# A change to a kernel

A Trainium2 kernel in raw Bass. Each change is traced through the code before it is run; then its result is given, and at the end why.

## The inputs

From the reference program:

~~~python
kernel_name = 'mk_gnn_preln_d1_gnn_r32_5e6e5a'
_drawn_inputs = setup_inputs
def setup_inputs(seed: int=0):
    np.random.seed(seed)
    _w = jnp.asarray
    def _rec_inputs():
        import jax
        import jax.numpy as jnp
        _gk = jax.random.key(seed)
        x = -0.0003713 + 1 * jax.random.normal(jax.random.fold_in(_gk, 1), (50000, 256), jnp.float32)
        src = jax.random.randint(jax.random.fold_in(_gk, 2), (25000,), 0, 50000, jnp.int32)
        dst = jnp.minimum((50000 * jax.random.uniform(jax.random.fold_in(_gk, 3), (25000,)) ** 2.0).astype(jnp.int32), 49999)
        _o = jnp.argsort(dst, stable=True)
        src = src[_o]
        dst = dst[_o]
        edge_attr_256 = -6.47781e-05 + 0.999943 * jax.random.normal(jax.random.fold_in(_gk, 12), (25000, 256), jnp.float32)
        return (x, src, dst, edge_attr_256)
    x, src, dst, edge_attr_256 = _rec_inputs()
    def _L0_gnn_setup():
        import jax, jax.numpy as jnp
        import numpy as np
        N_NODES = 50000
        N_EDGES = 25000
        DIM2 = 256
        N_TYPES = 256
        N_HEADS = 4
        TEMP = 1.0
        key = jax.random.key(seed)
        ks = jax.random.split(key, 8)
        src_embedding = jax.random.normal(ks[0], (N_NODES, DIM2), jnp.float32)
        edge_embedding = jax.random.normal(ks[1], (N_EDGES, DIM2), jnp.float32)
        src_idx = jax.random.randint(ks[2], (N_EDGES,), 0, N_NODES)
        dst_idx = jax.random.randint(ks[3], (N_EDGES,), 0, N_NODES)
        W_fc = jax.random.normal(ks[4], (N_TYPES, DIM2), jnp.float32) / np.sqrt(DIM2)
        b_fc = jnp.zeros((N_TYPES,), jnp.float32)
        Q = jax.random.normal(ks[5], (N_HEADS, N_TYPES), jnp.float32) / np.sqrt(N_TYPES)
        Wg = jax.random.normal(ks[6], (N_HEADS, N_TYPES), jnp.float32) / np.sqrt(N_TYPES)
        bg = jnp.zeros((N_HEADS,), jnp.float32)
        return {'src_embedding': src_embedding, 'edge_embedding': edge_embedding, 'W_fc': W_fc, 'b_fc': b_fc, 'Q': Q, 'Wg': Wg, 'bg': bg, 'src_idx': src_idx, 'dst_idx': dst_idx}
    _L0_gnn_all = _L0_gnn_setup()
    _L0_gnn_in = {k: v for k, v in _L0_gnn_all.items() if k in ('W_fc', 'b_fc', 'Q', 'Wg', 'bg')}
    del _L0_gnn_all
    return {'x': x, 'src': src, 'dst': dst, 'edge_attr_256': edge_attr_256, 'L0_gnn_W_fc': _L0_gnn_in['W_fc'], 'L0_gnn_b_fc': _L0_gnn_in['b_fc'], 'L0_gnn_Q': _L0_gnn_in['Q'], 'L0_gnn_Wg': _L0_gnn_in['Wg'], 'L0_gnn_bg': _L0_gnn_in['bg']}
def setup_inputs(seed=0):
    import zlib
    import numpy as np
    out = dict(_drawn_inputs(seed))
    spreads = {'L0_gnn_b_fc': (0.0, 0.737), 'L0_gnn_bg': (0.0, 0.8)}
    factors = {'L0_gnn_Q': 6.237, 'L0_gnn_Wg': 8.0}
    for name, (base, spread) in spreads.items():
        noise = np.random.default_rng([zlib.crc32(name.encode()), seed]).standard_normal(out[name].shape)
        drawn = base * np.exp(spread * noise) if base else spread * noise
        out[name] = jnp.asarray(drawn.astype(out[name].dtype))
    for name, factor in factors.items():
        out[name] = (out[name] * factor).astype(out[name].dtype)
    return out
~~~

## The kernel

This version passes the check below. Parts that the changes do not touch are left out, as marked.

~~~python
from contextlib import ExitStack
import concourse.bass as bass
from concourse import mybir
F32 = mybir.dt.float32
I32 = mybir.dt.int32
ALU = mybir.AluOpType
ACT = mybir.ActivationFunctionType
AX = mybir.AxisListType
P = 128
BIG = 1.0e30
LN_EPS = 1e-5
BODY = 16
ADD_LAG, TURN_LAG, RELU_LAG, MUL_LAG, OUT_LAG = 1, 2, 3, 4, 6
def gnn_layer(nc, x, src, dst, edge_attr, w_fc, b_fc, q_w, g_w, b_g, out):
    N, D = x.shape
    E = src.shape[0]
    T = w_fc.shape[0]
    H = q_w.shape[0]
    K = 2 * H
    C = 2 * H + 1
    KD, KT = D // P, T // P
    TILES = -(-E // P)
    LAST = E - (TILES - 1) * P
    BLK = -(-TILES // P)
    TP = BLK * P
    NODES = -(-N // P)
    NP1 = NODES + 1
    PAD = 1 << 16
    SHIFT = P.bit_length() - 1
    NT = T + K
    RING = 124
    QUADS = -(-TILES // 4)
    STAGE = 8
    SPILL = TILES - RING - STAGE
    BEHIND = 12
    AHEAD_OF_PE = 36
    FIRST = 8
    TAIL = 16
    PARTS, PART = 4, 147
    COLS = PARTS * PART
    COUNT_ROW = 96
    TURNS_IN = (0, 1, 6)
    assert RING % 4 == 0 and SPILL % STAGE == 0 and SPILL <= RING and TILES % 4 == 0
    LN_GROUPS = ([(t, 1) for t in (0, 1)] + [(t, 2) for t in (2, 4, 6)] + [(t, 4) for t in range(8, TILES - 8, 4)]
                 + [(t, 2) for t in range(TILES - 8, TILES - 2, 2)] + [(t, 1) for t in (TILES - 2, TILES - 1)])
    LN_GROUP_OF = [g for g, (t0, n) in enumerate(LN_GROUPS) for _ in range(n)]
    MEASURED_IN = ([-3, -2, -1, -1, 0, 1, 2, 3, 4, 4, 5, 5] + [t - 6 for t in range(12, TILES - 8)]
                   + [TILES - 12, TILES - 11] + [t - 4 for t in range(TILES - 6, TILES - 2)]
                   + [t - 3 for t in (TILES - 2, TILES - 1)])
    COLLECTED_IN = [MEASURED_IN[t0 + n - 1] for t0, n in LN_GROUPS]
    assert len(LN_GROUP_OF) == len(MEASURED_IN) == TILES and MEASURED_IN == sorted(MEASURED_IN)
    assert all(c + 2 < t0 + 1 for c, (t0, n) in zip(COLLECTED_IN, LN_GROUPS))
    GROUP = 4
    GROUPS = -(-NODES // GROUP)
    STEPS = TILES + NODES - 1
    AHEAD = 12
    HALF = AHEAD // 2
    TURNS = STEPS // AHEAD
    NEEDS = STEPS // HALF
    WORDS = 2 * HALF
    HALVES = -(-STEPS // HALF)
    THREES = -(-(N // (GROUP * P)) // 3)
    POS = 12
    SLOTS = POS // 4
# ... lines 65 to 67 left out
    FULL = N // (GROUP * P)
    assert GROUPS == FULL + 1 and FULL % 2 == 1
    LAST_WHOLE = (N - FULL * GROUP * P) // P
    XS, YS = 4, 4
    PERIOD = 12
    ROUNDS = FULL // PERIOD
    BY_POOL = (0,)
    assert FULL % 4 == 1 and (FULL - 1) % 4 in BY_POOL
    assert PERIOD % SLOTS == 0 and PERIOD % XS == 0 and LAST_WHOLE == 2 and N % P and FULL % PERIOD == 1
    scratch = nc.dram_tensor("p_spill", [SPILL // 4 * P, 4 * T], F32).ap()
    words_out = nc.dram_tensor("words", [P, 16], I32).ap()
    with ExitStack() as ctx:
        def sb(name, shape, dt=F32):
            return ctx.enter_context(nc.sbuf_tensor(name, shape, dt))
        def sem(name):
            return ctx.enter_context(nc.semaphore(name))
        bank = ctx.enter_context(nc.psum_tensor("bank", [P, 8, 512], F32))
        p_keep = sb("p_keep", [P, RING + STAGE, T])
        arena = sb("arena", [P, 10240])
        logits = sb("logits", [P, TP, K])
        w_all = sb("w_all", [P, KD, NT])
        bias = sb("bias", [P, NT])
        ident = sb("ident", [P, P])
        ones = sb("ones", [P, P])
# ... lines 92 to 94 left out
        dst_f = sb("dst_f", [P, BLK, P])
# ... lines 96 to 104 left out
        column = sb("column", [P, P], I32)
        tab = sb("tab", [P, 48])
        tab_i = sb("tab_i", [P, 48], I32)
        next_i = sb("next_i", [P, BLK, 2], I32)
        next_f = sb("next_f", [P, BLK, 2])
# ... lines 110 to 123 left out
        RW = BLK * P
        o = XS * GROUP * D
        run = arena[:, o:o + C * RW].rearrange("p (k e) -> p k e", k=C); o += C * RW
        tot = arena[:, o:o + C * RW].rearrange("p (k e) -> p k e", k=C); o += C * RW
        joins = arena[:, o:o + RW + 1]; o += RW + 1
        neg = arena[:, o:o + RW + 1]; o += RW + 1
        in_first = arena[:, o:o + RW]; o += RW
        in_last = arena[:, o:o + RW]; o += RW
        end = arena[:, o:o + RW]; o += RW
        def small(base, o, *dims):
            n = 1
            for d in dims:
                n *= d
            flat_ = base[:, o:o + n]
            names = "abcd"[:len(dims)]
            if len(dims) > 1:
                flat_ = flat_.rearrange("p (" + " ".join(names) + ") -> p " + " ".join(names),
                                        **{k: d for k, d in zip(names[1:], dims[1:])})
            return flat_, o + n
        cm, o = small(arena, o, BLK, 2)
        one_node, o = small(arena, o, BLK)
        wc, o = small(arena, o, BLK, 2)
        cneg, o = small(arena, o, BLK, 2)
        wneg, o = small(arena, o, BLK)
        keep_cols, o = small(arena, o, BLK, 2, C)
        far_m, o = small(arena, o, BLK, 2, H)
        m_all, o = small(arena, o, BLK, 2, H)
        ex, o = small(arena, o, BLK, 2, H)
# ... lines 152 to 160 left out
        own, o = small(after_rows, o, BLK, 2, C)
# ... lines 162 to 166 left out
        sel_1 = after_rows[:, 0:BLK * STEPS].rearrange("p (b s) -> p b s", b=BLK)
        assert BLK * STEPS <= H * RW + 2 * (TP + 1)
        spare = spread[:, :, :].rearrange("p k n -> p (k n)")
        w_run = spare[:, 0:H * RW].rearrange("p (k e) -> p k e", k=H)
        keep_neg = spare[0:C, H * RW:H * RW + 2 * TP].rearrange("p (s t) -> p s t", s=2)
        keep_row = wgt[0:C, 0:2 * TP].rearrange("p (s t) -> p s t", s=2)
        xin = arena[:, 0:XS * GROUP * D].rearrange("p (s q d) -> p s q d", s=XS, q=GROUP)
        yout = arena[:, XS * GROUP * D:(XS + YS) * GROUP * D].rearrange("p (s q d) -> p s q d", s=YS, q=GROUP)
# ... lines 175 to 180 left out
        after = tail[:, o:o + BLK * COLS].rearrange("p (b s) -> p b s", b=BLK); o += BLK * COLS
# ... lines 182 to 192 left out
        dst_0 = tab[:, o:o + 1]; o += 1
# ... lines 194 to 218 left out
        table_step, table_summed, rows_copied = sem("table_step"), sem("table_summed"), sem("rows_copied")
        words_stored, words_in = sem("words_stored"), sem("words_in")
        dve_step, pool_step = sem("dve_step"), sem("pool_step")
        gathered = [sem(f"gathered{k}") for k in range(BODY)]
        ea_in = [sem(f"ea_in{k}") for k in range(4)]
        stats_done, mv_done = sem("stats_done"), sem("mv_done")
        std_done, rstd_done, norm_ready = sem("std_done"), sem("rstd_done"), sem("norm_ready")
        ln_done, added, turned, relu_done = sem("ln_done"), sem("added"), sem("turned"), sem("relu_done")
        multiplied, p_out, padded = sem("multiplied"), sem("p_out"), sem("padded")
        spilled = [sem("spilled0"), sem("spilled1")]
        next_in = sem("next_in")
        rows_turned, rows_read = sem("rows_turned"), sem("rows_read")
        keep_ready, keep_turned, keep_set = sem("keep_ready"), sem("keep_turned"), sem("keep_set")
        ends_ready, ends_turned = sem("ends_ready"), sem("ends_turned")
        chain_ready, chain_turned = sem("chain_ready"), sem("chain_turned")
        diff_ready, exp_done = sem("diff_ready"), sem("exp_done")
# ... lines 235 to 242 left out
        def rows_of(t):
            return LAST if t == TILES - 1 else P
        def x_row(t):
            return p_keep[0:rows_of(t), t, :] if t < RING else xg[0:rows_of(t), t % BODY, :]
# ... lines 247 to 253 left out
            def load_ea(quad):
                if quad >= 4:
                    sp.wait_ge(added, 4 * quad - BODY + 4)
                to = ea[:, 4 * (quad % 4):4 * (quad % 4) + 4, :]
                if quad < QUADS - 1:
                    sp.dma_start(to, ea_rows[:, 4 * quad:4 * quad + 4, :]).then_inc(ea_in[quad % 4], 16)
                else:
                    sp.dma_start(to[:, 0:3, :], ea_rows[:, 4 * quad:4 * quad + 3, :]).then_inc(ea_in[quad % 4], 16)
                    sp.dma_start(to[0:LAST, 3, :], edge_attr[(TILES - 1) * P:E, :]).then_inc(ea_in[quad % 4], 16)
            def spill(n4):
                half = (n4 // 4) % 2
                sp.wait_ge(p_out, (RING + n4 + 4) // 2)
                sp.dma_start(scratch[n4 // 4 * P:(n4 // 4 + 1) * P, :],
                             p_keep[:, RING + 4 * half:RING + 4 * half + 4, :].rearrange("p t d -> p (t d)")
                             ).then_inc(spilled[half], 16)
            whole = (TILES - 1) * P
            def load_tiles(tile, dram, e0, done_):
                n = (whole - e0) // P - P
                sp.dma_start(tile[:, 0, :], dram[e0:e0 + P * P].rearrange("(t e) -> t e", e=P)).then_inc(done_, 16)
                sp.dma_start(tile[0:n, 1, :], dram[e0 + P * P:whole].rearrange("(t e) -> t e", e=P)).then_inc(done_, 16)
                sp.dma_start(tile[n:n + 1, 1, 0:LAST], dram[whole:E].rearrange("(t e) -> t e", t=1)).then_inc(done_, 16)
# ... lines 275 to 322 left out
            def reload(quad, half):
                steps = sp.value_load(free_of[:, bass.ds(4 * quad + 3, 1)], min_val=AHEAD + 1, max_val=STEPS + AHEAD)
                sp.wait_ge(stepped, steps)
                sp.dma_start(p_keep[:, bass.ds(4 * quad, 4), :].rearrange("p t d -> p (t d)"),
                             scratch[bass.ds(quad * P, P), :]).then_inc(reloaded[half], 16)
# ... lines 328 to 393 left out
            def normalize(t):
                m, n = t % BODY, rows_of(t)
                act.wait_ge(norm_ready, LN_GROUP_OF[t] + 1)
                if t >= 4:
                    act.wait_ge(turned, t - 4 + 1)
                nc.scalar.activation(u[0:n, t % 4, :], x_row(t), ACT.Relu, bias=negmr[0:n, m:m + 1],
                                     scale=rstd[0:n, m:m + 1]).then_inc(ln_done, 1)
            def relu(t):
                n = rows_of(t)
                act.wait_ge(turned, t + 1)
                if t >= 4:
                    act.wait_ge(multiplied, t - 4 + 1)
                nc.scalar.activation(msg_t[:, t % 4, :, 0:n],
                                     bank[:, TURNS_IN[t % len(TURNS_IN)], 0:D].rearrange("p (c e) -> p c e", c=KD)[:, :, 0:n],
                                     ACT.Relu).then_inc(relu_done, 1)
            def root(g):
                (t, n), m = LN_GROUPS[g], LN_GROUPS[g][0] % BODY
                act.wait_ge(mv_done, t + n)
                nc.scalar.activation(rstd[:, m:m + n], mv[:, m:m + n, 1], ACT.Sqrt, bias=eps[:, 0:1]).then_inc(std_done, 1)
# ... lines 413 to 419 left out
            def copy_rows(to, n):
                act.wait_ge(table_summed, n + 2)
                nc.scalar.activation(to, bank[:, 7, 0:to.shape[1]], ACT.Copy).then_inc(rows_copied, 1)
# ... lines 423 to 444 left out
            def load_x(g, slot):
                act.dma_start(xin[:, slot, :, :], x_rows[:, bass.ds(g * GROUP, GROUP), :]).then_inc(x_in[slot], 16)
# ... lines 447 to 461 left out
            def clear(z):
                nc.scalar.activation(bank[:, 2 * z:2 * z + 2, :], zero[:, 0:1].unsqueeze(2).broadcast_to([P, 2, 512]),
                                     ACT.Copy).then_inc(zeroed, 1)
# ... lines 465 to 472 left out
            def load_last_x():
                slot = FULL % XS
                act.dma_start(xin[:, slot, 0:LAST_WHOLE, :],
                              x[FULL * GROUP * P:last_row, :].rearrange("(t p) d -> p t d", p=P)
                              ).then_inc(x_in[slot], 16)
                act.dma_start(xin[0:N % P, slot, LAST_WHOLE, :], x[last_row:N, :]).then_inc(x_in[slot], 16)
            def places(z, n):
                return bank[:, 2 * z:2 * z + 2, :].rearrange("p b (h t) -> p (b h) t", h=2)[:, 0:n, :]
            def sigmoid(g, k, steps):
                act.wait_ge(stepped, steps)
                nc.scalar.activation(yout[:, k % YS, :, :], places(k % SLOTS, GROUP), ACT.Sigmoid).then_inc(sig_done, 1)
            def steps_of(three):
                word = act.value_load(done_of[:, bass.ds(three, 1)], min_val=0, max_val=(1 << 30) - 1)
                return word & 1023, (word >> 10) & 1023, word >> 20
            def store(g, slot):
                act.wait_ge(summed, g + 1)
                act.dma_start(o_rows[:, bass.ds(g * GROUP, GROUP), :], yout[:, slot, :, :]).then_inc(stored[slot], 16)
            def store_last_whole():
                act.wait_ge(last_summed, 1)
                act.dma_start(o_rows[:, (FULL - 1) * GROUP:FULL * GROUP, :], yout[:, (FULL - 1) % YS, :, :]
                              ).then_inc(stored[(FULL - 1) % YS], 16)
# ... lines 494 to 545 left out
        def _(pe):
# ... lines 547 to 583 left out
            def sum_rel(part):
                if part:
                    pe.wait_ge(rows_copied, part)
                else:
                    pe.wait_ge(table_step, 16)
                for b in range(BLK):
                    n = (P, COUNT_ROW + 1)[b]
                    last = nc.tensor.matmul(bank[:, 7, 0:PART], change[0:n, b, :],
                                            after[0:n, b, part * PART:(part + 1) * PART],
                                            start=(b == 0), stop=(b == BLK - 1))
                last.then_inc(table_summed, 1)
            def sum_tiles(half):
                pe.wait_ge(rows_copied, PARTS + half)
                for b in range(BLK):
                    n = rows_in_block[b]
                    last = nc.tensor.matmul(bank[:, 7, 0:2 * PART], ones[0:n, :],
                                            after[0:n, b, half * 2 * PART:(half + 1) * 2 * PART],
                                            start=(b == 0), stop=(b == BLK - 1))
                last.then_inc(table_summed, 1)
            def turn(t):
                n = rows_of(t)
                pe.wait_ge(added, t + 1)
                if t >= len(TURNS_IN):
                    pe.wait_ge(relu_done, t - len(TURNS_IN) + 1)
                for c in range(KD):
                    last = nc.tensor.transpose(bank[:, TURNS_IN[t % len(TURNS_IN)], c * P:c * P + n],
                                               u[0:n, t % 4, c * P:(c + 1) * P], ident[0:n, 0:n])
                last.then_inc(turned, 1)
            def multiply(t):
                n = rows_of(t)
                pe.wait_ge(relu_done, t + 1)
                if t >= 4:
                    pe.wait_ge(p_out, (t - 4) // 2 + 1)
                for c in range(KD):
                    last = nc.tensor.matmul(bank[0:n, 2 + t % 4, 0:NT], msg_t[:, t % 4, c, 0:n], w_all[:, c, :],
                                            start=(c == 0), stop=(c == KD - 1))
                last.then_inc(multiplied, 1)
            pe.wait_ge(idx_ready, 1)
            for k in range(TILES + MUL_LAG):
                if 0 <= k - TURN_LAG < TILES:
                    turn(k - TURN_LAG)
                if k == MUL_LAG:
                    pe.wait_ge(w_ready, 1)
                if 0 <= k - MUL_LAG:
                    multiply(k - MUL_LAG)
# ... lines 629 to 640 left out
                elif k == 52:
                    sum_tiles(1)
            pe.wait_ge(p_out, TILES // 2)
            for k in range(K):
                for b in range(BLK):
                    last = nc.tensor.transpose(bank[:, k // 2, (k % 2) * TP + b * P:(k % 2) * TP + (b + 1) * P],
                                               logits[:, b * P:(b + 1) * P, k], ident[:, :])
                if k % H == H - 1:
                    last.then_inc(rows_turned, 1)
            def turn_ends(cols, m, b0):
                for side in range(2):
                    for b in range(BLK):
                        last = nc.tensor.transpose(bank[0:m, b0, side * TP + b * P:side * TP + (b + 1) * P],
                                                   cols(b, side), ident[:, :])
                return last
            def turn_chain(m, count):
                pe.wait_ge(chain_ready, count)
                for b in range(BLK):
                    for side in range(2):
                        o = 2 * P + (2 * b + side) * C
                        last = nc.tensor.transpose(bank[:, 7, o:o + m], chain[0:m, side, b * P + side:(b + 1) * P + side],
                                                   ident[0:m, 0:m])
                last.then_inc(chain_turned, 1)
            edge_of = lambda b, side: b * P + (P - 1) * side
            pe.wait_ge(keep_ready, 1)
            turn_ends(lambda b, side: keep_cols[:, b, side, :], C, 5).then_inc(keep_turned, 1)
            pe.wait_ge(ends_ready, 1)
            turn_ends(lambda b, side: top[:, :, edge_of(b, side)], H, 6).then_inc(ends_turned, 1)
            turn_chain(H, 1)
            pe.wait_ge(ends_ready, 2)
            turn_ends(lambda b, side: own[:, b, side, :], C, 6).then_inc(ends_turned, 1)
            turn_chain(C, 2)
            pe.wait_ge(c_ready, 1)
            c_of = lambda b: run[:, 8, b * P:(b + 1) * P]
            for n, o, cols in ((7, 2 * P, slice(0, P)), (6, 0, slice(P, STEPS))):
# ... lines 676 to 681 left out
            def steps(half, s0, k0, n, apart=3):
# ... lines 683 to 685 left out
                for k in range(n):
                    if k % apart == 0:
                        pe.wait_ge(spread_ready, s0 + k0 + min(k + apart, n))
                    p_at = nc.s_assert_within(words[k], 0, (RING + STAGE - 1) * T,
                                              skip_runtime_bounds_check_because=bound_by_shape)
                    place = nc.s_assert_within(words[HALF + k], 0, (POS - 1) * T,
                                               skip_runtime_bounds_check_because=bound_by_shape)
                    nc.tensor.matmul(places[:, bass.ds(place, T)], spread[:, k0 + k, :], p_rows[:, bass.ds(p_at, T)],
                                     start=False, stop=True, skip_group_check=True).then_inc(stepped, 1)
            pe.wait_ge(words_in, 64)
            pe.sem_inc(stepped, AHEAD)
            steps(0, 0, 0, HALF, 1)
# ... lines 698 to 705 left out
        def _(dve):
            steps = [0]
            def then(ins):
                steps[0] += 1
                ins.then_inc(dve_step, 1)
                dve.wait_ge(dve_step, steps[0])
            v = nc.vector
            v.memset(src_i, 0).then_inc(pads_set, 1)
            v.memset(dst_i, PAD).then_inc(pads_set, 1)
            v.memset(later_i, PAD).then_inc(pads_set, 1)
            v.memset(next_i[:, :, :], -1).then_inc(pads_set, 1)
            v.memset(words, 0).then_inc(pads_set, 1)
            dve.wait_ge(const_set, 10)
# ... lines 719 to 727 left out
            def finish_weights():
                dve.wait_ge(wq_done, 1)
                v.tensor_copy(w_all[:, :, T:NT], bank[:, 4, 0:KD * K].rearrange("p (c k) -> p c k", c=KD))
                then(v.tensor_copy(bias[:, T:NT], bank[:, 4, KD * K:(KD + 1) * K]))
                v.tensor_tensor(bias[:, T + H:NT], bias[:, T + H:NT], bg_b[:, :], ALU.add).then_inc(w_ready, 1)
            def table_work(k):
# ... lines 734 to 795 left out
                elif k == 33:
                    dve.wait_ge(table_step, 22)
                    v.tensor_scalar(words[0:HALVES, HALF:WORDS], place_nj, float(T), None, ALU.mult).then_inc(table_step, 1)
                elif k == 34:
                    v.tensor_scalar(slot_nj, tile_nj, float(RING), -float(RING), ALU.is_ge, ALU.mult).then_inc(table_step, 1)
# ... lines 801 to 809 left out
                elif k == 38:
                    dve.wait_ge(table_step, 27)
                    v.tensor_scalar(words[0:HALVES, 0:HALF], slot_nj, float(T), None, ALU.mult).then_inc(table_step, 1)
                elif k == 39:
                    v.tensor_copy(need_i, node_nj[:, HALF - 1:HALF]).then_inc(table_step, 1)
                elif k == 40:
                    dve.wait_ge(table_step, 29)
                    v.tensor_scalar(need_i, need_i, 2, None, ALU.arith_shift_right).then_inc(table_step, 1)
                elif k == 41:
                    dve.wait_ge(table_step, 30)
# ... lines 820 to 824 left out
                elif k == 43:
                    dve.wait_ge(table_step, 32)
                    v.tensor_scalar(words[0:HALVES, 12:13], need_n, 257.0, None, ALU.add).then_inc(table_step, 1)
                elif k == 44:
                    v.tensor_tensor(done_k, end_k, over_k, ALU.add).then_inc(table_step, 1)
# ... lines 830 to 833 left out
                elif k == 46:
                    v.tensor_scalar(high_k, done_k[:, 2:3], float(1 << 20), None, ALU.mult).then_inc(table_step, 1)
                elif k == 47:
                    dve.wait_ge(table_step, 35)
# ... lines 838 to 844 left out
                elif k == 50:
                    v.tensor_scalar(words[:, 14:15], step_of[:, 0:1], 1.0 + AHEAD, None, ALU.add).then_inc(table_step, 1)
                elif k == 51:
                    dve.wait_ge(next_in, 80)
                    v.tensor_copy(next_f[:, :, :], next_i[:, :, :])
            def measure(t):
                m, n = t % BODY, rows_of(t)
                dve.wait_ge(gathered[m], 16 * (t // BODY) + 16)
                v.bn_stats(stats[0:n, m, :], x_row(t)).then_inc(stats_done, 1)
            def add_edge(t):
                n, q = rows_of(t), (t // 4) % 4
                dve.wait_ge(ln_done, t + 1)
                dve.wait_ge(ea_in[q], 16 * (t // BODY) + 16 + (16 if t // 4 == QUADS - 1 else 0))
                v.tensor_tensor(u[0:n, t % 4, :], u[0:n, t % 4, :], ea[0:n, t % BODY, :], ALU.add).then_inc(added, 1)
            def evict_two(t):
# ... lines 860 to 866 left out
                if t + 2 < TILES:
# ... lines 868 to 870 left out
                    v.tensor_tensor(p_keep[:, slot:slot + 2, :], bank[:, b:b + 2, 0:T],
                                    bias[:, 0:T].unsqueeze(1).broadcast_to([P, 2, T]), ALU.add).then_inc(p_out, 1)
                else:
                    v.memset(p_keep[:, slot + 1, :], 0.0).then_inc(padded, 1)
# ... lines 875 to 881 left out
            def collect(g):
                t, n = LN_GROUPS[g]
                dve.wait_ge(stats_done, t + n)
                for a in range(t, t + n):
                    rows, m = rows_of(a), a % BODY
                    v.bn_aggr(mv[0:rows, m, :], stats[0:rows, m, :]).then_inc(mv_done, 1)
            def invert(g):
                (t, n), m = LN_GROUPS[g], LN_GROUPS[g][0] % BODY
                dve.wait_ge(std_done, g + 1)
                v.reciprocal(rstd[:, m:m + n], rstd[:, m:m + n]).then_inc(rstd_done, 1)
                dve.wait_ge(rstd_done, g + 1)
                v.scalar_tensor_tensor(negmr[:, m:m + n], mv[:, m:m + n, 0], -1.0, rstd[:, m:m + n],
                                       ALU.mult, ALU.mult).then_inc(norm_ready, 1)
# ... lines 895 to 908 left out
                if k == 0:
                    finish_weights()
                table_work(k)
            dve.wait_ge(turned, TILES)
            dve.wait_ge(multiplied, TILES)
            same, same_next = joins[:, 0:RW], joins[:, 1:RW + 1]
            neg_same, neg_next = neg[:, 0:RW], neg[:, 1:RW + 1]
            per_blk = lambda a: a.rearrange("p (b e) -> p b e", b=BLK)
            row = lambda k: bank[:, k // 2, (k % 2) * RW:(k % 2 + 1) * RW]
            at_ends = lambda a, k: a.rearrange("p k (b e) -> p b e k", b=BLK)[:, :, 0:P:P - 1, 0:k]
            for_b = lambda a: a.unsqueeze(2).broadcast_to([P, BLK, 2])
            for_k = lambda a, k: a.unsqueeze(3).broadcast_to([P, BLK, 2, k])
            swap = lambda a: a[:, :, ::-1, :]
            v.tensor_scalar(bank[:, 7, P:2 * P], column[:, :], dst_0, None, ALU.subtract)
            v.memset(joins[:, 0:RW + 1:P], 0.0)
            then(v.tensor_tensor(per_blk(same)[:, :, 1:P], dst_f[:, :, 1:P], dst_f[:, :, 0:P - 1], ALU.is_equal))
            v.memset(tot[:, 0, :], 1.0)
            v.tensor_scalar(neg, joins, 1.0, BIG, ALU.subtract, ALU.mult)
            v.tensor_tensor(cm, next_f[:, :, :], dst_f[:, :, 0:P:P - 1], ALU.is_equal)
            then(v.tensor_tensor(one_node, dst_f[:, :, 0], dst_f[:, :, P - 1], ALU.is_equal))
            then(v.tensor_tensor(wc, cm, for_b(one_node), ALU.mult))
            v.tensor_copy(keep_cols, for_k(wc, C)).then_inc(keep_ready, 1)
            dve.wait_ge(rows_turned, 1)
            for n in range(H):
                ins = v.tensor_tensor_scan(w_run[:, n, :], neg_same, row(n), 0.0, ALU.add, ALU.max)
            then(ins)
            dve.wait_ge(rows_turned, 2)
            for n in range(H):
                ins = v.tensor_tensor_scan(top[:, n, ::-1], neg_next[:, ::-1], w_run[:, n, ::-1], -BIG,
                                           ALU.add, ALU.max)
            then(ins)
            dve.sem_inc(ends_ready, 1)
            v.tensor_tensor(w_run, bank[:, 0:2, :].rearrange("p b (k e) -> p (b k) e", k=2), top, ALU.subtract
                            ).then_inc(diff_ready, 1)
            for n in range(H, K):
                v.tensor_tensor_scan(run[:, n, :], same, row(n), 0.0, ALU.mult, ALU.add)
            v.tensor_tensor_scan(run[:, K, :], same, tot[:, 0, :], 0.0, ALU.mult, ALU.add).then_inc(rows_read, 1)
            v.tensor_scalar(cneg, cm, 1.0, BIG, ALU.subtract, ALU.mult)
            v.tensor_scalar(wneg, one_node, 1.0, BIG, ALU.subtract, ALU.mult)
            v.tensor_scalar(end, same_next, -1.0, 1.0, ALU.mult, ALU.add)
            def link(k, keeps, pad, ops, count):
                dve.wait_ge(ends_turned, count)
                ends = bank[0:k, 6, :].rearrange("p (s t) -> p s t", s=2)
                v.memset(chain_pads, pad)
                v.tensor_tensor_scan(chain[0:k, 0, 1:TP + 1], keeps[0:k, 0, :], ends[:, 1, :], pad, *ops)
                then(v.tensor_tensor_scan(chain[0:k, 1, 0:TP][:, ::-1], keeps[0:k, 1, ::-1], ends[:, 0, ::-1], pad, *ops))
                dve.sem_inc(chain_ready, 1)
            from_far = bank[:, 7, 2 * P:2 * P + BLK * 2 * C].rearrange("p (b s k) -> p b s k", b=BLK, s=2)
            dve.wait_ge(keep_set, 2)
            link(H, keep_neg, -BIG, (ALU.add, ALU.max), 1)
            dve.wait_ge(exp_done, 1)
            for n in range(H):
                ins = v.tensor_tensor_scan(run[:, n, :], same, w_run[:, n, :], 0.0, ALU.mult, ALU.add)
            then(ins)
            then(v.tensor_tensor(run, run, end.unsqueeze(1).broadcast_to([P, C, RW]), ALU.mult))
            dve.wait_ge(chain_turned, 1)
            own_top = at_ends(top, H)
            then(v.tensor_tensor(far_m, from_far[:, :, :, 0:H], for_k(cneg, H), ALU.add))
            v.tensor_tensor(m_all, own_top, far_m, ALU.max)
            then(v.tensor_tensor(ex, swap(far_m), for_k(for_b(wneg), H), ALU.add))
            then(v.tensor_tensor(m_all, m_all, ex, ALU.max))
            v.tensor_tensor(ex, own_top, m_all, ALU.subtract).then_inc(diff_ready, 1)
            for n in range(C):
                ins = v.tensor_tensor_scan(tot[:, n, ::-1], same_next[:, ::-1], run[:, n, ::-1], 0.0,
                                           ALU.mult, ALU.add)
            then(ins)
            dve.wait_ge(exp_done, 2)
            own_tot = at_ends(tot, C)
            v.tensor_tensor(own[:, :, :, 0:H], own_tot[:, :, :, 0:H], ex, ALU.mult)
            then(v.tensor_copy(own[:, :, :, H:C], own_tot[:, :, :, H:C]))
            dve.sem_inc(ends_ready, 1)
            over_h = lambda a: a.unsqueeze(1).broadcast_to([P, H, RW])
            deg = run[:, 8, :]
            then(v.tensor_scalar(deg, tot[:, K, :], 1.0, None, ALU.max))
            then(v.reciprocal(deg, deg))
            then(v.tensor_tensor(run[:, 0:H, :], tot[:, H:K, :], over_h(deg), ALU.mult))
            link(C, keep_row, 0.0, (ALU.mult, ALU.add), 2)
            then(v.tensor_tensor(run[:, 4:6, :], run[:, 0:2, :], run[:, 2:4, :], ALU.max))
            then(v.tensor_tensor(run[:, 4, :], run[:, 4, :], run[:, 5, :], ALU.max))
            v.tensor_tensor(run[:, 0:H, :], run[:, 0:H, :], over_h(run[:, 4, :]), ALU.subtract).then_inc(diff_ready, 1)
            dve.wait_ge(chain_turned, 2)
            flat3 = lambda a: a.rearrange("p b s k -> p (b s) k")
# ... lines 991 to 999 left out
            then(v.tensor_reduce(flat2(mx), flat3(mn), AX.X, ALU.max))
            v.tensor_tensor(mn, mn, for_k(mx, H), ALU.subtract).then_inc(diff_ready, 1)
            sums, total = tot[:, 0:H, :], run[:, 8, :]
            pair = lambda a: a.rearrange("p (g k) e -> p g k e", g=2)
            then(v.tensor_scalar(sums, sums, 1e-9, None, ALU.max))
            then(v.tensor_tensor(tot[:, 4:6, :], pair(sums)[:, :, 0, :], pair(sums)[:, :, 1, :], ALU.mult))
            v.tensor_tensor(tot[:, 6, :], tot[:, 4, :], tot[:, 5, :], ALU.mult)
            dve.wait_ge(rows_copied, PARTS + 2)
            for b in range(BLK):
                v.tensor_scalar(sel_1[:, b, :], step_tile[:, :], tile_f[:, b:b + 1], None, ALU.is_equal)
# ... lines 1010 to 1034 left out
                        else:
                            ins = v.scalar_tensor_tensor(by_end(b, side), w_of, g_of, by_end(b, side), ALU.mult, ALU.add)
                then(ins)
            for b in range(BLK):
                v.tensor_scalar(in_first[:, b * P:(b + 1) * P], dst_f[:, b, :], dst_f[:, b, 0:1], None, ALU.is_equal)
                v.tensor_scalar(in_last[:, b * P:(b + 1) * P], dst_f[:, b, :], dst_f[:, b, P - 1:P], None, ALU.is_equal)
            then(v.tensor_tensor(total, total, tot[:, 6, :], ALU.mult))
            then(v.copy_predicated(total, in_last.bitcast(I32), run[:, 5, :]))
            then(v.copy_predicated(total, in_first.bitcast(I32), run[:, 4, :]))
            dve.sem_inc(c_ready, 1)
            def spreads(s0, k0, n):
                dve.wait_ge(stepped, s0 + k0 + n)
                for k in range(k0, k0 + n):
                    v.tensor_scalar(spread[:, k, :], bank[:, 7, P:2 * P], rel[:, bass.ds(s0 + k, 1)],
                                    wgt[:, bass.ds(s0 + k, 1)], ALU.is_equal, ALU.mult).then_inc(spread_ready, 1)
            def need_word(n):
                return dve.value_load(needs_of[:, bass.ds(n, 1)], min_val=257, max_val=(1 << 15) - 1)
            def need(n):
                word = need_word(n)
                dve.wait_ge(p_ready, word & 255)
                dve.wait_ge(zeroed, word >> 8)
# ... lines 1056 to 1089 left out
_INS = ['x', 'src', 'dst', 'edge_attr_256', 'L0_gnn_W_fc', 'L0_gnn_b_fc', 'L0_gnn_Q', 'L0_gnn_Wg', 'L0_gnn_bg']
_OUTS = [((50000, 256), 'float32')]
def kernel(**inputs):
# ... lines 1093 to 1098 left out
    for name in _INS:
        a = _np.ascontiguousarray(inputs[name])
        arrays[f"in_{name}_dram"] = a
        args.append(nc.dram_tensor(f"in_{name}_dram", a.shape, _mybir.dt.from_np(a.dtype), kind="ExternalInput").ap())
    for i, (shape, dtype) in enumerate(_OUTS):
        dt = _mybir.dt.from_np(_np.dtype(dtype))
        args.append(nc.dram_tensor(f"out_{i}_dram", shape, dt, kind="ExternalOutput").ap())
# ... lines 1106 to 1109 left out
~~~

## The check

Each version is built for the chip and then run in the instruction-level simulator with its race detector on. The run must end, and the outputs must be finite and agree with the reference within bounds. A version can fail by a data race, a semaphore race, a deadlock, NaN or inf, wrong values, a read of memory that it has not written, or a refusal by the build. The simulator fills memory that was never written with NaN and refuses most reads of bytes that still belong to an earlier tile. The race detector takes semaphore waits and drains, with what follows from them, as order. Queue order serves between TensorE's matmuls and transposes, except in the row-tile case below; on another engine it does not order a compute instruction's write after an earlier compute instruction's read, whatever the distance. It also counts as data races, when nothing orders them, two engines on one PSUM bank and 32-partition quadrant, reads included; two matmuls from different row tiles of one tiling mode into one bank and quadrant; and two Pool instructions in which different Q7 cores both read or both write the same 16 partitions, the cores being counted from each operand's start partition. A wait on an engine's compute instruction covers its earlier compute instructions. Most reads of SBUF or PSUM bytes last written under another tensor's name are refused, padding included.

## Change 1, to the kernel above

~~~diff
--- before.py
+++ after.py
@@ -125,11 +125,7 @@
         o = XS * GROUP * D
         run = arena[:, o:o + C * RW].rearrange("p (k e) -> p k e", k=C); o += C * RW
         tot = arena[:, o:o + C * RW].rearrange("p (k e) -> p k e", k=C); o += C * RW
-        joins = arena[:, o:o + RW + 1]; o += RW + 1
-        neg = arena[:, o:o + RW + 1]; o += RW + 1
-        in_first = arena[:, o:o + RW]; o += RW
-        in_last = arena[:, o:o + RW]; o += RW
-        end = arena[:, o:o + RW]; o += RW
+        w_run = arena[:, o:o + H * RW].rearrange("p (k e) -> p k e", k=H); o += H * RW
         def small(base, o, *dims):
             n = 1
             for d in dims:
@@ -140,12 +136,6 @@
                 flat_ = flat_.rearrange("p (" + " ".join(names) + ") -> p " + " ".join(names),
                                         **{k: d for k, d in zip(names[1:], dims[1:])})
             return flat_, o + n
-        cm, o = small(arena, o, BLK, 2)
-        one_node, o = small(arena, o, BLK)
-        wc, o = small(arena, o, BLK, 2)
-        cneg, o = small(arena, o, BLK, 2)
-        wneg, o = small(arena, o, BLK)
-        keep_cols, o = small(arena, o, BLK, 2, C)
         far_m, o = small(arena, o, BLK, 2, H)
         m_all, o = small(arena, o, BLK, 2, H)
         ex, o = small(arena, o, BLK, 2, H)
@@ -167,8 +157,23 @@
         sel_1 = after_rows[:, 0:BLK * STEPS].rearrange("p (b s) -> p b s", b=BLK)
         assert BLK * STEPS <= H * RW + 2 * (TP + 1)
         spare = spread[:, :, :].rearrange("p k n -> p (k n)")
-        w_run = spare[:, 0:H * RW].rearrange("p (k e) -> p k e", k=H)
-        keep_neg = spare[0:C, H * RW:H * RW + 2 * TP].rearrange("p (s t) -> p s t", s=2)
+        o = 0
+        joins = spare[:, o:o + RW + 1]; o += RW + 1
+        neg = spare[:, o:o + RW + 1]; o += RW + 1
+        in_first = spare[:, o:o + RW]; o += RW
+        in_last = spare[:, o:o + RW]; o += RW
+        less = spare[:, o:o + RW]; o += RW
+        cm, o = small(spare, o, BLK, 2)
+        one_node, o = small(spare, o, BLK)
+        wc, o = small(spare, o, BLK, 2)
+        cneg, o = small(spare, o, BLK, 2)
+        wneg, o = small(spare, o, BLK)
+        count_at, o = small(spare, o, BLK, 2)
+        keep_cols, o = small(spare, o, BLK, 2, C)
+        assert o <= AHEAD * P, o
+        w_flat = w_all[:, :, :].rearrange("p c n -> p (c n)")
+        assert 2 * TP <= KD * NT
+        keep_neg = w_flat[0:C, 0:2 * TP].rearrange("p (s t) -> p s t", s=2)
         keep_row = wgt[0:C, 0:2 * TP].rearrange("p (s t) -> p s t", s=2)
         xin = arena[:, 0:XS * GROUP * D].rearrange("p (s q d) -> p s q d", s=XS, q=GROUP)
         yout = arena[:, XS * GROUP * D:(XS + YS) * GROUP * D].rearrange("p (s q d) -> p s q d", s=YS, q=GROUP)
@@ -219,6 +224,7 @@
         table_step, table_summed, rows_copied = sem("table_step"), sem("table_summed"), sem("rows_copied")
         words_stored, words_in = sem("words_stored"), sem("words_in")
         dve_step, pool_step = sem("dve_step"), sem("pool_step")
+        node_step = sem("node_step")
         gathered = [sem(f"gathered{k}") for k in range(BODY)]
         ea_in = [sem(f"ea_in{k}") for k in range(4)]
         stats_done, mv_done = sem("stats_done"), sem("mv_done")
@@ -228,7 +234,7 @@
         spilled = [sem("spilled0"), sem("spilled1")]
         next_in = sem("next_in")
         rows_turned, rows_read = sem("rows_turned"), sem("rows_read")
-        keep_ready, keep_turned, keep_set = sem("keep_ready"), sem("keep_turned"), sem("keep_set")
+        keep_turned, keep_set = sem("keep_turned"), sem("keep_set")
         ends_ready, ends_turned = sem("ends_ready"), sem("ends_turned")
         chain_ready, chain_turned = sem("chain_ready"), sem("chain_turned")
         diff_ready, exp_done = sem("diff_ready"), sem("exp_done")
@@ -645,7 +651,7 @@
                 for b in range(BLK):
                     last = nc.tensor.transpose(bank[:, k // 2, (k % 2) * TP + b * P:(k % 2) * TP + (b + 1) * P],
                                                logits[:, b * P:(b + 1) * P, k], ident[:, :])
-                if k % H == H - 1:
+                if k in (1, H - 1, K - 1):
                     last.then_inc(rows_turned, 1)
             def turn_ends(cols, m, b0):
                 for side in range(2):
@@ -662,7 +668,7 @@
                                                    ident[0:m, 0:m])
                 last.then_inc(chain_turned, 1)
             edge_of = lambda b, side: b * P + (P - 1) * side
-            pe.wait_ge(keep_ready, 1)
+            pe.wait_ge(node_step, 8)
             turn_ends(lambda b, side: keep_cols[:, b, side, :], C, 5).then_inc(keep_turned, 1)
             pe.wait_ge(ends_ready, 1)
             turn_ends(lambda b, side: top[:, :, edge_of(b, side)], H, 6).then_inc(ends_turned, 1)
@@ -846,7 +852,62 @@
                     v.tensor_scalar(words[:, 14:15], step_of[:, 0:1], 1.0 + AHEAD, None, ALU.add).then_inc(table_step, 1)
                 elif k == 51:
                     dve.wait_ge(next_in, 80)
-                    v.tensor_copy(next_f[:, :, :], next_i[:, :, :])
+                    v.tensor_copy(next_f[:, :, :], next_i[:, :, :]).then_inc(node_step, 1)
+            same, same_next = joins[:, 0:RW], joins[:, 1:RW + 1]
+            neg_same, neg_next = neg[:, 0:RW], neg[:, 1:RW + 1]
+            per_blk = lambda a: a.rearrange("p (b e) -> p b e", b=BLK)
+            for_b = lambda a: a.unsqueeze(2).broadcast_to([P, BLK, 2])
+            for_k = lambda a, k: a.unsqueeze(3).broadcast_to([P, BLK, 2, k])
+            def node_work(k):
+                b = k % 2
+                blk = slice(b * P, (b + 1) * P)
+                if k == 60:
+                    v.memset(joins[:, 0:RW + 1:P], 0.0).then_inc(node_step, 1)
+                elif k == 62:
+                    v.tensor_tensor(per_blk(same)[:, :, 1:P], dst_f[:, :, 1:P], dst_f[:, :, 0:P - 1], ALU.is_equal
+                                    ).then_inc(node_step, 1)
+                elif k == 64:
+                    dve.wait_ge(node_step, 3)
+                    v.tensor_scalar(neg, joins, 1.0, BIG, ALU.subtract, ALU.mult).then_inc(node_step, 1)
+                elif k == 66:
+                    v.tensor_tensor(cm, next_f[:, :, :], dst_f[:, :, 0:P:P - 1], ALU.is_equal).then_inc(node_step, 1)
+                elif k == 68:
+                    v.tensor_tensor(one_node, dst_f[:, :, 0], dst_f[:, :, P - 1], ALU.is_equal).then_inc(node_step, 1)
+                elif k == 70:
+                    dve.wait_ge(node_step, 6)
+                    v.tensor_tensor(wc, cm, for_b(one_node), ALU.mult).then_inc(node_step, 1)
+                elif k == 72:
+                    dve.wait_ge(node_step, 7)
+                    v.tensor_copy(keep_cols, for_k(wc, C)).then_inc(node_step, 1)
+                elif k == 74:
+                    v.tensor_scalar(cneg, cm, 1.0, BIG, ALU.subtract, ALU.mult).then_inc(node_step, 1)
+                elif k == 76:
+                    v.tensor_scalar(wneg, one_node, 1.0, BIG, ALU.subtract, ALU.mult).then_inc(node_step, 1)
+                elif k in (78, 79):
+                    v.tensor_tensor_scan(in_first[:, blk], same[:, blk], ones[:, :], 0.0, ALU.mult, ALU.add
+                                         ).then_inc(node_step, 1)
+                elif k in (82, 83):
+                    dve.wait_ge(node_step, 12)
+                    v.tensor_tensor_scan(less[:, blk][:, ::-1], same_next[:, blk][:, ::-1], in_first[:, blk][:, ::-1], 0.0,
+                                         ALU.mult, ALU.max).then_inc(node_step, 1)
+                elif k == 86:
+                    dve.wait_ge(node_step, 14)
+                    v.tensor_copy(count_at, per_blk(less)[:, :, 0:P:P - 1]).then_inc(node_step, 1)
+                elif k in (88, 89):
+                    dve.wait_ge(node_step, 15)
+                    v.reciprocal(less[:, blk], less[:, blk]).then_inc(node_step, 1)
+                elif k == 92:
+                    dve.wait_ge(node_step, 17)
+                    v.tensor_scalar(less, less, -1.0, None, ALU.mult).then_inc(node_step, 1)
+                elif k in (94, 95):
+                    v.tensor_scalar(in_first[:, blk], dst_f[:, b, :], dst_f[:, b, 0:1], None, ALU.is_equal
+                                    ).then_inc(node_step, 1)
+                elif k in (96, 97):
+                    v.tensor_scalar(in_last[:, blk], dst_f[:, b, :], dst_f[:, b, P - 1:P], None, ALU.is_equal
+                                    ).then_inc(node_step, 1)
+                elif k == 100:
+                    dve.wait_ge(rows_copied, PARTS + 2)
+                    v.tensor_scalar(bank[:, 7, P:2 * P], column[:, :], dst_0, None, ALU.subtract).then_inc(node_step, 1)
             def measure(t):
                 m, n = t % BODY, rows_of(t)
                 dve.wait_ge(gathered[m], 16 * (t // BODY) + 16)
@@ -909,30 +970,19 @@
                 if k == 0:
                     finish_weights()
                 table_work(k)
+                node_work(k)
             dve.wait_ge(turned, TILES)
             dve.wait_ge(multiplied, TILES)
-            same, same_next = joins[:, 0:RW], joins[:, 1:RW + 1]
-            neg_same, neg_next = neg[:, 0:RW], neg[:, 1:RW + 1]
-            per_blk = lambda a: a.rearrange("p (b e) -> p b e", b=BLK)
             row = lambda k: bank[:, k // 2, (k % 2) * RW:(k % 2 + 1) * RW]
             at_ends = lambda a, k: a.rearrange("p k (b e) -> p b e k", b=BLK)[:, :, 0:P:P - 1, 0:k]
-            for_b = lambda a: a.unsqueeze(2).broadcast_to([P, BLK, 2])
-            for_k = lambda a, k: a.unsqueeze(3).broadcast_to([P, BLK, 2, k])
             swap = lambda a: a[:, :, ::-1, :]
-            v.tensor_scalar(bank[:, 7, P:2 * P], column[:, :], dst_0, None, ALU.subtract)
-            v.memset(joins[:, 0:RW + 1:P], 0.0)
-            then(v.tensor_tensor(per_blk(same)[:, :, 1:P], dst_f[:, :, 1:P], dst_f[:, :, 0:P - 1], ALU.is_equal))
-            v.memset(tot[:, 0, :], 1.0)
-            v.tensor_scalar(neg, joins, 1.0, BIG, ALU.subtract, ALU.mult)
-            v.tensor_tensor(cm, next_f[:, :, :], dst_f[:, :, 0:P:P - 1], ALU.is_equal)
-            then(v.tensor_tensor(one_node, dst_f[:, :, 0], dst_f[:, :, P - 1], ALU.is_equal))
-            then(v.tensor_tensor(wc, cm, for_b(one_node), ALU.mult))
-            v.tensor_copy(keep_cols, for_k(wc, C)).then_inc(keep_ready, 1)
-            dve.wait_ge(rows_turned, 1)
+            dve.wait_ge(node_step, 23)
             for n in range(H):
+                if n % 2 == 0:
+                    dve.wait_ge(rows_turned, n // 2 + 1)
                 ins = v.tensor_tensor_scan(w_run[:, n, :], neg_same, row(n), 0.0, ALU.add, ALU.max)
             then(ins)
-            dve.wait_ge(rows_turned, 2)
+            dve.wait_ge(rows_turned, 3)
             for n in range(H):
                 ins = v.tensor_tensor_scan(top[:, n, ::-1], neg_next[:, ::-1], w_run[:, n, ::-1], -BIG,
                                            ALU.add, ALU.max)
@@ -941,11 +991,11 @@
             v.tensor_tensor(w_run, bank[:, 0:2, :].rearrange("p b (k e) -> p (b k) e", k=2), top, ALU.subtract
                             ).then_inc(diff_ready, 1)
             for n in range(H, K):
-                v.tensor_tensor_scan(run[:, n, :], same, row(n), 0.0, ALU.mult, ALU.add)
-            v.tensor_tensor_scan(run[:, K, :], same, tot[:, 0, :], 0.0, ALU.mult, ALU.add).then_inc(rows_read, 1)
-            v.tensor_scalar(cneg, cm, 1.0, BIG, ALU.subtract, ALU.mult)
-            v.tensor_scalar(wneg, one_node, 1.0, BIG, ALU.subtract, ALU.mult)
-            v.tensor_scalar(end, same_next, -1.0, 1.0, ALU.mult, ALU.add)
+                ins = v.tensor_tensor_scan(run[:, n, :], same, row(n), 0.0, ALU.mult, ALU.add)
+            ins.then_inc(rows_read, 1)
+            dve.wait_ge(rows_read, 1)
+            v.scalar_tensor_tensor(run[:, H:K, :], same_next.unsqueeze(1).broadcast_to([P, H, RW]), 1.0, run[:, H:K, :],
+                                   ALU.subtract, ALU.mult)
             def link(k, keeps, pad, ops, count):
                 dve.wait_ge(ends_turned, count)
                 ends = bank[0:k, 6, :].rearrange("p (s t) -> p s t", s=2)
@@ -960,7 +1010,6 @@
             for n in range(H):
                 ins = v.tensor_tensor_scan(run[:, n, :], same, w_run[:, n, :], 0.0, ALU.mult, ALU.add)
             then(ins)
-            then(v.tensor_tensor(run, run, end.unsqueeze(1).broadcast_to([P, C, RW]), ALU.mult))
             dve.wait_ge(chain_turned, 1)
             own_top = at_ends(top, H)
             then(v.tensor_tensor(far_m, from_far[:, :, :, 0:H], for_k(cneg, H), ALU.add))
@@ -968,20 +1017,18 @@
             then(v.tensor_tensor(ex, swap(far_m), for_k(for_b(wneg), H), ALU.add))
             then(v.tensor_tensor(m_all, m_all, ex, ALU.max))
             v.tensor_tensor(ex, own_top, m_all, ALU.subtract).then_inc(diff_ready, 1)
-            for n in range(C):
+            for n in range(K):
                 ins = v.tensor_tensor_scan(tot[:, n, ::-1], same_next[:, ::-1], run[:, n, ::-1], 0.0,
-                                           ALU.mult, ALU.add)
+                                           ALU.mult, ALU.max if n < H else ALU.add)
             then(ins)
             dve.wait_ge(exp_done, 2)
-            own_tot = at_ends(tot, C)
+            own_tot = at_ends(tot, K)
             v.tensor_tensor(own[:, :, :, 0:H], own_tot[:, :, :, 0:H], ex, ALU.mult)
-            then(v.tensor_copy(own[:, :, :, H:C], own_tot[:, :, :, H:C]))
+            v.tensor_scalar(own[:, :, :, H:K], own_tot[:, :, :, H:K], -1.0, None, ALU.mult)
+            then(v.tensor_copy(own[:, :, :, K], count_at))
             dve.sem_inc(ends_ready, 1)
             over_h = lambda a: a.unsqueeze(1).broadcast_to([P, H, RW])
-            deg = run[:, 8, :]
-            then(v.tensor_scalar(deg, tot[:, K, :], 1.0, None, ALU.max))
-            then(v.reciprocal(deg, deg))
-            then(v.tensor_tensor(run[:, 0:H, :], tot[:, H:K, :], over_h(deg), ALU.mult))
+            then(v.tensor_tensor(run[:, 0:H, :], tot[:, H:K, :], over_h(less), ALU.mult))
             link(C, keep_row, 0.0, (ALU.mult, ALU.add), 2)
             then(v.tensor_tensor(run[:, 4:6, :], run[:, 0:2, :], run[:, 2:4, :], ALU.max))
             then(v.tensor_tensor(run[:, 4, :], run[:, 4, :], run[:, 5, :], ALU.max))
@@ -1035,9 +1082,6 @@
                         else:
                             ins = v.scalar_tensor_tensor(by_end(b, side), w_of, g_of, by_end(b, side), ALU.mult, ALU.add)
                 then(ins)
-            for b in range(BLK):
-                v.tensor_scalar(in_first[:, b * P:(b + 1) * P], dst_f[:, b, :], dst_f[:, b, 0:1], None, ALU.is_equal)
-                v.tensor_scalar(in_last[:, b * P:(b + 1) * P], dst_f[:, b, :], dst_f[:, b, P - 1:P], None, ALU.is_equal)
             then(v.tensor_tensor(total, total, tot[:, 6, :], ALU.mult))
             then(v.copy_predicated(total, in_last.bitcast(I32), run[:, 5, :]))
             then(v.copy_predicated(total, in_first.bitcast(I32), run[:, 4, :]))
~~~

### Trace

1. The hunks in order.
 - The arena loses joins, neg, in_first, in_last, end and the small masks, and gains `w_run` after `tot`.
 - `spare` (the `spread` tensor) gains joins, neg, in_first, in_last, less, the masks and `count_at`. `keep_neg` moves into `w_all`.
 - `node_step` is added and `keep_ready` removed.
 - `rows_turned` gets a third increment, and PE waits `node_step` 8.
 - `node_work` runs in the DVE loop. It includes an early write of bank 7 columns 128:256.
 - After the loop the count scan and the `end` multiply go. `run[:, H:K]` is negated and masked, and the reverse scans use max for n < H.
 - `own` and the mean use `count_at` and `less`. The late in_first and in_last writes go.

2. Sizes. E = 25000 gives TILES = 196, LAST = 40, BLK = 2, RW = TP = 256, H = 4, K = 8, C = 9.
 - In `spare`: 257 + 257 + 3*256 = 1282, then 4+2+4+4+2+4+36 = 56, total 1338. The limit AHEAD*P is 1536.
 - `w_all` holds 2*264 = 528 floats and `keep_neg` needs 512.
 - In the arena, run is 4096:6400, tot 6400:8704, w_run 8704:9728. The small blocks that follow start lower than before, so nothing grows. `yout` ends at 8192, below `w_run`.

3. Counting `node_step`: k=51 gives 1, 60 gives 2, 62 gives 3. 64 waits 3 and gives 4. 66 gives 5, 68 gives 6. 70 waits 6 and gives 7; 72 waits 7 and gives 8. 74 and 76 give 9 and 10; 78 and 79 give 11 and 12. 82 and 83 wait 12 and give 13 and 14. 86 waits 14 and gives 15. 88 and 89 wait 15 and give 16 and 17. 92 waits 17 and gives 18. 94 to 97 give 19 to 22, and 100 gives 23. The final `dve.wait_ge(node_step, 23)` matches, and only DVE increments, so no wait can be met by another engine.

4. Is any DVE read or overwrite in `node_work` unordered?
 - `neg` and the count scans read joins after 3.
 - `cm` reads `next_f`, step 1, already covered by the wait for 3.
 - `wc` waits 6, which covers both cm and one_node; cneg and wneg follow that wait.
 - `less` reads in_first after 12.
 - The in-place reciprocal follows the copy to count_at by the wait for 15, and the negation waits 17.
 - In_first is overwritten at 94, after its readers at 82 and 83 (14) were waited for.

 Each pair has its wait.

5. Are the joins bytes all written? The memset covers columns 0, 128 and 256, and the compare covers 1:128 of each block. `same_next` of block 1 ends at 256, which is written. `ones[:, :]` is [128,128], matching one block; the wait on `const_set` 10 comes before the loop, though the writer of `ones` is not printed.

6. Do the counts match? The forward scan of ones restarts where same = 0. A run of 3 gives 1, 2, 3. The reverse scan `same_next*state` max in_first gives 3, 3, 3. Counts are at least 1, so the reciprocal is finite and dropping the max with 1 changes nothing.

7. Arena and `w_all` reuse. `w_run` overlaps loop buffers, and its first write follows `turned` TILES and `multiplied` TILES, the same cover that `tot` had. `keep_neg` overwrites weights that PE reads. Its writer is in left-out lines, but its data come from the transposes signalled by `keep_turned`, issued by PE after every multiply. The Trainium skill's TensorE page states that matmuls complete in program order, so a wait on `keep_turned` covers the weight reads.

8. PE no longer waits for `keep_ready`. Can it hit bank 5 while DVE evicts it? `pe.wait_ge(p_out, TILES // 2)` = 98 stands before the row transposes, and a wait on a DVE instruction covers earlier ones. The eviction lines are partly left out (evict_two), but that wait already guarded the transposes into banks 2 and 3. Afterwards DVE reads rows only from banks 0 to 3. `keep_cols` is complete at 8.

9. `rows_turned`: PE increments after k=1, 3 and 7. DVE waits 1 for n=0,1 (bank 0), 2 for n=2,3 (bank 1), and 3 before `top` and the rows in banks 2 and 3. While DVE reads bank 0, PE writes banks 1 to 3. The old value 2 meant all rows, and that wait became 3. No other printed waiter exists.

10. Bank 7 at k=100. PE writes bank 7 in sum_rel and sum_tiles, the last printed at k=52, and ACT reads it in copy_rows. DVE waits `rows_copied` 6. The sixth copy needs the last sum, so both engines are finished with that bank. Does the wait hang? PE needs 5 copies by its k=52, so ACT makes those in its loop. The call for the sixth is in left-out lines, and a place after ACT's loop would stall DVE; the printed lines do not settle its place. PE next touches bank 7 in turn_chain, after `chain_ready`, a DVE increment after this write. Nothing printed changes columns 128:256 in between. `dst_0` is written in lines left out.

11. Negated sums. `(same_next - 1) * run` gives -run at a run's end and 0 elsewhere. `dve.wait_ge(rows_read, 1)` orders this in-place update after the scans. The reverse add scan then spreads -total: for total 7, it gives -7 throughout. Times `less` = -1/3 gives 7/3, the positive mean. `own[..., H:K]` is multiplied by -1, positive again. The update has no semaphore of its own, but later `then` waits stand before the tot scans read it.

12. Softmax sums. Run rows 0 to 3 are cumulative sums of exponentials, nondecreasing, so max backward picks the last value, what end-masking and adding gave. Their scans end in `then`, so removing the `end` multiply leaves the order intact.

13. `own[:, :, :, K]` is [P,2,2], and so is `count_at` (columns 0 and 127 of each block). The `then` on that copy covers the two writes before it, then `ends_ready` rises. All operands are fp32 SBUF with at most three free dims. Is run row 8 now read unwritten? Printed readers are `total` and `c_of`. The first writer of `total` lies in the left-out lines 1010 to 1034; the old row 8 held a reciprocal degree, which no printed line feeds into it.

14. Lifetime in `spread`. In_first and in_last must last to copy_predicated. The first `spreads` write follows those `then` waits. keep_cols is read by PE, and DVE later waits `keep_set` 2, downstream of that read. Whether another view uses `spread` during k=60 onward is not shown; `w_run` and `keep_neg`, the two printed earlier views, both left it.

15. Weighing. Every printed count, alias and sign closes. The riskiest access is the early bank 7 write, closed by `dve.wait_ge(rows_copied, PARTS + 2)`; next is `keep_neg` over the weights, closed by PE order through `keep_turned`. Remaining doubt sits in unseen lines. The forecast is a pass.

Verdict before the run: it passes the check (chance of passing: 80 in 100).

### Result

The version passed the check. It also gave the right result on a Trainium2 chip.

## Why change 1 passed

A near version failed with a data race:

~~~text
PsumBankConflict: PSUM bank conflict (core 0): DVE READ(bank) and the earlier PE WRITE(bank) both use PSUM bank 0, partitions 0-31, and nothing orders them: the earlier instruction is PE instruction #833 and engine DVE is only synchronized with PE instructions through #831.
Prior Instruction I-5005 :  PE Matmult out=[dt.float32@bank_set+384:[[4096, 128], [1, 128]]] in=[dt.float32@ident_set:[[128, 128], [1, 128]], dt.float32@logits_set+1025:[[2048, 128], [8, 128]]] start_tensor_calc=True stop_tensor_calc=True is_transpose=True tile_size=(128, 128) tile_position=(0, 0) 
[cut]
~~~

From that version to this one:

~~~diff
--- before.py
+++ after.py
@@ -652,5 +652,5 @@
                     last = nc.tensor.transpose(bank[:, k // 2, (k % 2) * TP + b * P:(k % 2) * TP + (b + 1) * P],
                                                logits[:, b * P:(b + 1) * P, k], ident[:, :])
-                if k in (0, H - 1, K - 1):
+                if k in (1, H - 1, K - 1):
                     last.then_inc(rows_turned, 1)
             def turn_ends(cols, m, b0):
@@ -979,6 +979,6 @@
             dve.wait_ge(node_step, 23)
             for n in range(H):
-                if n < 2:
-                    dve.wait_ge(rows_turned, n + 1)
+                if n % 2 == 0:
+                    dve.wait_ge(rows_turned, n // 2 + 1)
                 ins = v.tensor_tensor_scan(w_run[:, n, :], neg_same, row(n), 0.0, ALU.add, ALU.max)
             then(ins)
~~~

The easiest place to break is the finer handoff of the turned rows. Row k lies in bank `k // 2`, so rows 0 and 1 share bank 0. PE now raises `rows_turned` by `if k in (1, H - 1, K - 1):`, that is after k = 1, 3 and 7. DVE waits 1 before rows 0 and 1, 2 before rows 2 and 3, and 3 before `top` and everything later. DVE therefore opens a bank only after PE's last write to it.

The near version incremented after k = 0 while DVE still waited for 1 at n = 0. PE's next transposes, k = 1, wrote columns 256 to 511 of that bank. The message names `bank_set+384` with `logits_set+1025`, which is k = 1, b = 1: PE #833. DVE was ordered only through #831, the last transpose of k = 0. The columns differ, but the PSUM page and the check's rule both forbid two engines on one bank and quadrant, whatever the address.

The moved increment is what closes this. The regrouped waits pair with it: `if n % 2 == 0:` puts one wait at each bank. The kernel before the change kept these accesses apart by first raising the semaphore after k = 3, when banks 0 and 1 were both complete.

The trace in hindsight. Step 9 decided it: it lists the increments at k=1, 3 and 7, pairs each wait with its bank, and notes that PE is in banks 1 to 3 while DVE reads bank 0. Step 15 did not rank this handoff among the riskiest, though the near version's message shows it was where the change could break. Steps 5, 7, 8, 10, 13 and 14 rested partly on left-out lines. The pass settles, for the check, step 10's doubt whether DVE's wait for the sixth `rows_copied` at k == 100 is ever met, step 7's reuse of `w_all`, and the first writer of `total` in step 13. The separate chip run gave the right result too.

To carry over. When a change splits one semaphore handoff of PSUM results into earlier parts, check that each increment comes after the producer's last write to the whole bank, and not just after the row that the consumer reads first.
